# Fused GroupNorm, gated sparsifier and residual kernel: PSUM initialisation, DMA reload waits and conditional-branch synchronisation

A Trainium2 kernel in raw Bass, reviewed for correctness before it was run.

## The reference

~~~python
import numpy as np
import jax
import jax.numpy as jnp
def _softmax(x, axis=-1):
    return jax.nn.softmax(x, axis=axis)
def _gelu(x):
    return jax.nn.gelu(x, approximate=True)
def _silu(x):
    return jax.nn.silu(x)
def _sigmoid(x):
    return jax.nn.sigmoid(x)
def _layernorm(x, axis=-1, eps=1e-5):
    m = jnp.mean(x, axis=axis, keepdims=True)
    v = jnp.var(x, axis=axis, keepdims=True)
    return (x - m) / jnp.sqrt(v + eps)
def _scatter_add(tgt, idx, src, axis=0):
    return tgt.at[idx].add(src)
def _segment_sum(src, seg, n):
    return jax.ops.segment_sum(src, seg, n)
kernel_name = 'mk_conv_preact_d1_conv_nchw512_abde29'
def setup_inputs(seed: int = 0):
    np.random.seed(seed)
    _w = jnp.asarray
    def _rec_inputs():
        import jax
        import jax.numpy as jnp
        _gk = jax.random.key(seed)
        x = -8.268e-05 + 0.9999 * jax.random.normal(jax.random.fold_in(_gk, 1), (32, 512, 56, 56), jnp.float32)
        return x
    x = _rec_inputs()
    def _L0_conv_setup():
        import jax, jax.numpy as jnp
        import numpy as np
        B, C, H, W = (32, 512, 56, 56)
        key = jax.random.key(seed)
        k1, k2, k3 = jax.random.split(key, 3)
        x = jax.random.normal(k1, (B, C, H, W), dtype=jnp.float32)
        scale = 1.0 / np.sqrt(C)
        W1 = jax.random.normal(k2, (C, C), dtype=jnp.float32) * scale
        W3 = jax.random.normal(k3, (C, C), dtype=jnp.float32) * scale
        return {'x': x, 'W1': W1, 'W3': W3}
    _L0_conv_all = _L0_conv_setup()
    _L0_conv_in = {k: v for k, v in _L0_conv_all.items() if k in ('W1', 'W3', )}
    del _L0_conv_all
    return {
        "x": x,
        "L0_conv_W1": _L0_conv_in["W1"],
        "L0_conv_W3": _L0_conv_in["W3"],
    }
def reference(x, L0_conv_W1, L0_conv_W3):
    import jax
    import jax.numpy as jnp
    def _L0_conv_ref(x, W1, W3):
        import jax, jax.numpy as jnp
        import numpy as np
        B, C, H, W = (32, 512, 56, 56)
        x = jax.nn.relu(x)
        avg_region = jnp.mean(x, axis=(2, 3), keepdims=True)
        peak_region = jnp.max(x, axis=(2, 3), keepdims=True)
        x = jnp.where(peak_region - avg_region < 0.5, 0.0, x)
        cmax = jnp.max(x, axis=1, keepdims=True)
        cmean = jnp.mean(x, axis=1, keepdims=True)
        bb = 1.0 - jnp.exp(-jnp.abs(cmax - cmean))
        x = bb * x
        x_max = jnp.max(x, axis=(2, 3), keepdims=True)
        pooled = jnp.mean(x, axis=(2, 3))
        control1 = jax.nn.sigmoid(pooled @ W1.T)[:, :, None, None]
        control3 = jax.nn.relu(pooled @ W3.T)
        control3 = jnp.where(control3 < 1.0, 1.2, control3)[:, :, None, None]
        thres = control1 * control3 * x_max
        return jnp.where(x < thres, 0.0, x)
    def _gn(v, G=32, eps=1e-5):
        B_, C_, H_, W_ = v.shape
        g = v.reshape(B_, G, C_ // G, H_, W_)
        m = jnp.mean(g, axis=(2, 3, 4), keepdims=True)
        s = jnp.var(g, axis=(2, 3, 4), keepdims=True)
        return ((g - m) / jnp.sqrt(s + eps)).reshape(v.shape)
    def _ln_c(v, eps=1e-6):
        m = jnp.mean(v, axis=1, keepdims=True)
        s = jnp.var(v, axis=1, keepdims=True)
        return (v - m) / jnp.sqrt(s + eps)
    def _ln_t(v, eps=1e-5):
        m = jnp.mean(v, axis=-1, keepdims=True)
        s = jnp.var(v, axis=-1, keepdims=True)
        return (v - m) / jnp.sqrt(s + eps)
    def _to_tokens(v):
        B_, C_, H_, W_ = v.shape
        return v.reshape(B_, C_, H_ * W_).transpose(0, 2, 1)
    def _from_tokens(t, like):
        B_, C_, H_, W_ = like.shape
        return t.transpose(0, 2, 1).reshape(B_, C_, H_, W_)
    x = x + _L0_conv_ref(_gn(x), L0_conv_W1, L0_conv_W3)
    return x
_drawn_inputs = setup_inputs
def setup_inputs(seed=0):
    import zlib
    import numpy as np
    out = dict(_drawn_inputs(seed))
    spreads = {}
    factors = {'L0_conv_W3': 7.162}
    for name, (base, spread) in spreads.items():
        noise = np.random.default_rng([zlib.crc32(name.encode()), seed]).standard_normal(out[name].shape)
        drawn = base * np.exp(spread * noise) if base else spread * noise
        out[name] = jnp.asarray(drawn.astype(out[name].dtype))
    for name, factor in factors.items():
        out[name] = (out[name] * factor).astype(out[name].dtype)
    return out
~~~

## The kernel before

This version read memory that it had not written, or went out of bounds:

~~~text
RuntimeError: Attempt to read data for psum tensor ps_rows (id: 2) accessed memory that's partially uninitialized
~~~

~~~python
from contextlib import ExitStack
import concourse.bass as bass
from concourse import mybir
F32 = mybir.dt.float32
BF16 = mybir.dt.bfloat16
I32 = mybir.dt.int32
ALU = mybir.AluOpType
ACT = mybir.ActivationFunctionType
AX = mybir.AxisListType
P = 128
GROUPS = 32
GN_EPS = 1e-5
PEAK_MARGIN = 0.5
CONTROL_FLOOR = 1.0
CONTROL_DEFAULT = 1.2
CHUNK = 392
BLOCK = 98
SUBSET = 128
BN_CHUNK = 448
SHARED = 2
class Sample:
    def __init__(self, i, parity):
        self.i, self.parity = i, parity
    def count(self, per_sample, upto):
        return self.i * (2 * per_sample) + (self.parity * per_sample + upto)
    def slot_count(self, upto):
        return self.i * 16 + 16 * upto
    def next(self):
        return Sample(self.i, 1) if self.parity == 0 else Sample(self.i + 1, 0)
class Steps:
    def __init__(self, eng, sem, sample, per_sample):
        self.eng, self.sem, self.sample, self.per_sample = eng, sem, sample, per_sample
        self.done = 0
    def step(self, ins):
        self.done += 1
        ins.then_inc(self.sem, 1)
    def wait(self, back=0):
        self.eng.wait_ge(self.sem, self.sample.count(self.per_sample, self.done - back))
def gated_sparsifier(nc, x, w1, w3, out):
    B, C, H, W = x.shape
    HW = H * W
    T = C // P
    TA = T - SHARED
    Q = HW // CHUNK
    J = CHUNK // BLOCK
    NBLK = Q * J
    BANKS = Q // 4
    NG = 4
    GC = Q // NG
    GPIX = GC * CHUNK
    POOLED_GROUPS = [(0, 2), (2, 3), (3, 4)]
    NPOOL = len(POOLED_GROUPS)
    HALF = HW // 2
    NBN = HW // BN_CHUNK
    PER_GROUP = C // GROUPS
    assert T == 4 and Q == 8 and HW == Q * CHUNK and CHUNK == J * BLOCK and B % 2 == 0
    assert NBN * BN_CHUNK == HW
    x_tiles = x.rearrange("b (t p) h w -> b p t (h w)", p=P)
    out_tiles = out.rearrange("b (t p) h w -> b p t (h w)", p=P)
    with ExitStack() as ctx:
        def sb(name, shape, dt=F32):
            return ctx.enter_context(nc.sbuf_tensor(name, shape, dt))
        def ps(name, shape):
            return ctx.enter_context(nc.psum_tensor(name, shape, F32))
        def sem(name):
            return ctx.enter_context(nc.semaphore(name))
        xs = sb("xs", [P, 2, T, HW])
        rs = sb("rs", [P, SHARED + 2 * TA, HW])
        mx = sb("mx", [P, HW])
        wt = sb("wt", [P, 2, T, C])
        ident = sb("ident", [P, P])
        group_avg = sb("group_avg", [P, P])
        chan_avg = sb("chan_avg", [P, 32])
        ones = sb("ones", [P, 1])
        row_pick = sb("row_pick", [P, 4])
        part_pick = sb("part_pick", [P, 2])
        ident_bf = sb("ident_bf", [P, P], BF16)
        cmean_rows = sb("cmean_rows", [P, BANKS, CHUNK])
        control_sb = cmean_rows[0:64, :, :].rearrange("p b f -> p (b f)")[:, 0:C]
        half_neg = sb("half_neg", [P, T])
        bnst = sb("bnst", [P, SHARED, NBN, 6])
        bnag = sb("bnag", [P, SHARED, 2])
        bnsq = sb("bnsq", [P, SHARED])
        st = sb("st", [P, 2, T])
        gst = sb("gst", [P, 2, T])
        gsq = sb("gsq", [P, T])
        gvar = sb("gvar", [P, T])
        geps = sb("geps", [P, T])
        rstd = sb("rstd", [P, T])
        mrs = sb("mrs", [P, T])
        shift = sb("shift", [P, T])
        rsum = sb("rsum", [P, T])
        peak = sb("peak", [P, T])
        margin = sb("margin", [P, T])
        least = sb("least", [P, 1])
        fails = sb("fails", [P, 1])
        flag = sb("flag", [1, 1], I32)
        fpeak = sb("fpeak", [P, T])
        fmargin = sb("fmargin", [P, T])
        keep = sb("keep", [P, T])
        cmax = sb("cmax", [P, NBLK])
        diff = sb("diff", [P, NBLK])
        negdiff = sb("negdiff", [P, NBLK])
        expd = sb("expd", [P, NBLK])
        bb = sb("bb", [P, NBLK])
        bb_rest = sb("bb_rest", [P, NBLK])
        bb_parts = sb("bb_parts", [P, 3, NBLK], BF16)
        ymax_parts = sb("ymax_parts", [P, T, NG])
        ymax = sb("ymax", [P, T])
        pooled = sb("pooled", [P, T, NPOOL])
        logits = sb("logits", [P, 2 * T])
        exp_neg = sb("exp_neg", [P, T])
        den = sb("den", [P, T])
        control1 = sb("control1", [P, T])
        c3_high = sb("c3_high", [P, T])
        c3_low = sb("c3_low", [P, T])
        control3 = sb("control3", [P, T])
        control = sb("control", [P, T])
        thres = sb("thres", [P, T])
        ps_pix = ps("ps_pix", [P, 4, 512])
        ps_rows = ps("ps_rows", [P, BANKS, 512])
        ps_small = ps("ps_small", [P, 512])
        ps_group = ps("ps_group", [P, 512])
        ps_cols = ps_small[0:BLOCK, 0:NBLK]
        ps_control = ps_small[:, 64:64 + 2 * T].rearrange("p (m t) -> p m t", t=T)
        ps_count = ps_small[0:1, 128:129]
        x_loaded = [[sem(f"x_loaded_{p}_{t}") for t in range(T)] for p in range(2)]
        x_stored = [[sem(f"x_stored_{p}_{t}") for t in range(T)] for p in range(2)]
        w_loaded = [sem("w1_loaded"), sem("w3_loaded")]
        settled = {e: sem(f"settled_{n}") for n, e in
                   (("pe", nc.tensor), ("dve", nc.vector), ("pool", nc.gpsimd))}
        const_step = sem("const_step")
        const_step_pool = sem("const_step_pool")
        mrs_ready = sem("mrs_ready")
        consts_ready = sem("consts_ready")
        ones_ready = sem("ones_ready")
        w_turned = sem("w_turned")
        wt_ready = sem("wt_ready")
        act_step = sem("act_step")
        stats_act = sem("stats_act")
        stats_dve = sem("stats_dve")
        group_sums = sem("group_sums")
        group_copied = sem("group_copied")
        pool_step = sem("pool_step")
        affine_ready = sem("affine_ready")
        relu_done = sem("relu_done")
        fails_ready = sem("fails_ready")
        count_ready = sem("count_ready")
        flag_ready = sem("flag_ready")
        mask_step = sem("mask_step")
        r_final = sem("r_final")
        rows_tried = sem("rows_tried")
        rows_final = sem("rows_final")
        rows_copied = sem("rows_copied")
        cols_ready = sem("cols_ready")
        max_half = sem("max_half")
        turned = sem("turned")
        cmax_part = sem("cmax_part")
        negdiff_ready = sem("negdiff_ready")
        expd_ready = sem("expd_ready")
        bb_ready = sem("bb_ready")
        bb_rows = sem("bb_rows")
        gated = sem("gated")
        pooled_ready = sem("pooled_ready")
        control_rows = sem("control_rows")
        control_copied = sem("control_copied")
        control_ready = sem("control_ready")
        logits_ready = sem("logits_ready")
        exp_neg_ready = sem("exp_neg_ready")
        dve_step = sem("dve_step")
        kept = sem("kept")
        added_dve = sem("added_dve")
        added_pool = sem("added_pool")
        def slot(parity, t):
            return t if t < SHARED else SHARED + TA * parity + (t - SHARED)
        def r_tile(s, t):
            return rs[:, slot(s.parity, t), :]
        DVE_CREDIT = 1
        POOL_CREDIT = 2 * (T - 1)
        def wait_r_slot_free(eng, s, t):
            if t == 0:
                eng.wait_ge(added_dve, s.count(1, 1))
            elif t == 1:
                eng.wait_ge(added_pool, s.count(T - 1, T - 1 + 1))
            else:
                eng.wait_ge(added_pool, s.count(T - 1, t))
        def wait_added(eng, s, t):
            if t == 0:
                eng.wait_ge(added_dve, s.count(1, 1 + DVE_CREDIT))
            else:
                eng.wait_ge(added_pool, s.count(T - 1, t + POOL_CREDIT))
        ADD_ORDER = [1, 0, 2, 3]
        RELU_ORDER = [2, 3, 1, 0]
        def wait_loaded(eng, s, t):
            eng.wait_ge(x_loaded[s.parity][t], s.slot_count(1))
        def each_sample(eng, body):
            with eng.Fori(0, B // 2 - 1) as i:
                for parity in range(2):
                    body(Sample(i, parity), True, True)
            for parity in range(2):
                body(Sample(B // 2 - 1, parity), parity == 0, False)
        def settle(eng):
            eng.sem_inc(settled[eng], 1)
        block = ctx.enter_context(nc.Block())
        @block.sync
        def _(sp):
            def load(s, t):
                sp.dma_start(xs[:, s.parity, t, :], x_tiles[bass.ds(s.i * 2 + s.parity, 1), :, t, :]
                             .rearrange("b p f -> (b p) f")).then_inc(x_loaded[s.parity][t], 16)
            def store(s, t):
                wait_added(sp, s, t)
                sp.dma_start(out_tiles[bass.ds(s.i * 2 + s.parity, 1), :, t, :]
                             .rearrange("b p f -> (b p) f"), xs[:, s.parity, t, :]
                             ).then_inc(x_stored[s.parity][t], 16)
            for t in range(T):
                load(Sample(0, 0), t)
            for m, w in enumerate((w1, w3)):
                sp.dma_start(rs[:, slot(1, SHARED + m), 0:T * C].rearrange("p (k c) -> p k c", k=T),
                             w.rearrange("(k p) c -> p k c", p=P)).then_inc(w_loaded[m], 16)
            for t in range(T):
                load(Sample(0, 1), t)
            def reload(s, t):
                sp.wait_ge(x_stored[s.parity][t], s.slot_count(1))
                load(Sample(s.i + 1, s.parity), t)
            def sample(s, _, has_second_next):
                for n, t in enumerate(ADD_ORDER):
                    store(s, t)
                    if has_second_next and n >= 1:
                        reload(s, ADD_ORDER[n - 1])
                if has_second_next:
                    reload(s, ADD_ORDER[-1])
            each_sample(sp, sample)
            for parity in range(2):
                for t in range(T):
                    sp.wait_ge(x_stored[parity][t], 16 * (B // 2))
        @block.tensor
        def _(pe):
            def channel_mean_tile(s, t, last_sem):
                for q in range(Q):
                    b, k = q // 4, q % 4
                    mm = pe.matmul(ps_rows[32 * k:32 * k + 32, b, 0:CHUNK], chan_avg[:, :],
                                   r_tile(s, t)[:, CHUNK * q:CHUNK * (q + 1)],
                                   start=(t == RELU_ORDER[0]), stop=(t == RELU_ORDER[-1]), skip_group_check=True,
                                   tile_position=(0, 32 * k))
                if last_sem is not None:
                    mm.then_inc(last_sem, 1)
            order = RELU_ORDER
            def group_stats(s):
                pe.wait_ge(stats_act, s.count(TA, TA))
                pe.wait_ge(stats_dve, s.count(1, 1))
                pe.matmul(ps_group[:, 0:2 * T], group_avg[:, :], st[:, :, :].rearrange("p a t -> p (a t)"),
                          start=True, stop=True).then_inc(group_sums, 1)
            def channel_mean_first(s):
                for n, t in enumerate(order[:-1]):
                    pe.wait_ge(relu_done, s.count(T, n + 1))
                    channel_mean_tile(s, t, None)
            pe.wait_ge(consts_ready, 1)
            pe.wait_ge(ones_ready, 1)
            for m in range(2):
                pe.wait_ge(w_loaded[m], 16)
                for k in range(T):
                    n = T * m + k
                    if n >= 4:
                        pe.wait_ge(wt_ready, n - 3)
                    for c in range(T):
                        mm = pe.transpose(ps_pix[:, n % 4, P * c:P * (c + 1)],
                                          rs[:, slot(1, SHARED + m), C * c + P * k:C * c + P * (k + 1)],
                                          ident[:, :])
                    mm.then_inc(w_turned, 1)
            group_stats(Sample(0, 0))
            channel_mean_first(Sample(0, 0))
            def sample(s, has_next, _):
                pe.wait_ge(fails_ready, s.count(1, 1))
                pe.matmul(ps_count, fails[:, :], ones[:, :], start=True, stop=True).then_inc(count_ready, 1)
                channel_mean_tile(s, order[-1], rows_tried)
                pe.wait_ge(flag_ready, s.count(1, 1))
                settle(pe)
                open_channels = pe.value_load(flag[0:1, 0:1], min_val=0, max_val=P)
                with pe.If(open_channels > 0):
                    pe.wait_ge(r_final, s.count(1, 1))
                    for n, t in enumerate(order):
                        channel_mean_tile(s, t, rows_final if n == T - 1 else None)
                with pe.Else():
                    pe.sem_inc(rows_final, 1)
                pe.wait_ge(rows_copied, s.count(1, 1))
                for b in range(BANKS):
                    for j in range(J):
                        first = 4 * J * b + j
                        mm = pe.matmul(ps_cols[:, first:first + 3 * J + 1:J],
                                       cmean_rows[:, b, BLOCK * j:BLOCK * (j + 1)], row_pick[:, :],
                                       start=True, stop=True)
                mm.then_inc(cols_ready, 1)
                for part in range(4):
                    if part % 2 == 0:
                        pe.wait_ge(max_half, s.count(2, part // 2 + 1))
                    if part >= 2:
                        pe.wait_ge(cmax_part, s.count(4, part - 1))
                    for n in range(8):
                        blk = 8 * part + n
                        mm = pe.transpose(ps_pix[0:BLOCK, 2 * (part % 2) + n // 4, P * (n % 4):P * (n % 4 + 1)],
                                          mx[:, BLOCK * blk:BLOCK * (blk + 1)], ident[:, :])
                    mm.then_inc(turned, 1)
                pe.wait_ge(bb_ready, s.count(1, 1))
                for g in range(NG):
                    if g >= 2:
                        pe.wait_ge(gated, s.count(NG * T, T * (g - 1)))
                    for n in range(GC * J):
                        blk = GC * J * g + n
                        for part in range(3):
                            mm = pe.matmul(ps_pix[:, 2 * (g % 2) + n // J, BLOCK * (n % J):BLOCK * (n % J + 1)],
                                           bb_parts[0:BLOCK, part, blk:blk + 1].to_broadcast([BLOCK, P]),
                                           ident_bf[0:BLOCK, 0:BLOCK], start=(part == 0), stop=(part == 2))
                    mm.then_inc(bb_rows, 1)
                for k in range(T):
                    pe.wait_ge(pooled_ready, s.count(T, k + 1))
                    for m in range(2):
                        mm = pe.matmul(ps_rows[32 * m:32 * m + NPOOL, 0, :], pooled[:, k, :], wt[:, m, k, :],
                                       start=(k == 0), stop=(k == T - 1), skip_group_check=True,
                                       tile_position=(0, 32 * m))
                mm.then_inc(control_rows, 1)
                pe.wait_ge(control_copied, s.count(1, 1))
                for c in range(T):
                    mm = pe.matmul(ps_control[:, :, c], control_sb[:, P * c:P * (c + 1)], part_pick[0:64, :],
                                   start=True, stop=True)
                mm.then_inc(control_ready, 1)
                if has_next:
                    group_stats(s.next())
                    channel_mean_first(s.next())
            each_sample(pe, sample)
        @block.scalar
        def _(act):
            def stats(s, t):
                steps = Steps(act, act_step, s, TA)
                steps.done = t - SHARED
                wait_loaded(act, s, t)
                wait_r_slot_free(act, s, t)
                steps.step(act.activation(r_tile(s, t), xs[:, s.parity, t, :], ACT.Square,
                                          scale=float(HW) ** -0.5, accum_out=st[:, 1, t:t + 1]))
                steps.wait()
                act.activation(r_tile(s, t), xs[:, s.parity, t, :], ACT.Identity,
                               scale=1.0 / HW, accum_out=st[:, 0, t:t + 1]).then_inc(stats_act, 1)
            def copy_group(s):
                act.wait_ge(group_sums, s.count(1, 1))
                act.activation(gst[:, :, :].rearrange("p a t -> p (a t)"), ps_group[:, 0:2 * T],
                               ACT.Identity).then_inc(group_copied, 1)
            def relu(s):
                act.wait_ge(affine_ready, s.count(1, 1))
                for t in RELU_ORDER:
                    if t < SHARED:
                        wait_r_slot_free(act, s, t)
                    act.activation(r_tile(s, t), xs[:, s.parity, t, :], ACT.Relu, bias=shift[:, t:t + 1],
                                   scale=rstd[:, t:t + 1], accum_out=rsum[:, t:t + 1]).then_inc(relu_done, 1)
            for t in range(SHARED, T):
                stats(Sample(0, 0), t)
            copy_group(Sample(0, 0))
            relu(Sample(0, 0))
            act.wait_ge(wt_ready, 2 * T)
            def sample(s, has_next, _):
                act.wait_ge(rows_tried, s.count(1, 1))
                act.wait_ge(rows_final, s.count(1, 1))
                act.activation(cmean_rows[:, :, :], ps_rows[:, :, 0:CHUNK], ACT.Identity).then_inc(rows_copied, 1)
                act.wait_ge(negdiff_ready, s.count(1, 1))
                act.activation(expd[0:BLOCK, :], negdiff[0:BLOCK, :], ACT.Exp).then_inc(expd_ready, 1)
                if has_next:
                    stats(s.next(), 2)
                for part, (g0, g1) in enumerate(POOLED_GROUPS):
                    for t in range(T):
                        act.wait_ge(gated, s.count(NG * T, T * (g1 - 1) + t + 1))
                        y = r_tile(s, t)[:, GPIX * g0:GPIX * g1]
                        ins = act.activation(y, y, ACT.Identity, accum_out=pooled[:, t, part:part + 1])
                        if part == NPOOL - 1:
                            ins.then_inc(pooled_ready, 1)
                act.wait_ge(control_rows, s.count(1, 1))
                act.activation(control_sb, ps_rows[0:64, 0, :], ACT.Identity).then_inc(control_copied, 1)
                act.wait_ge(logits_ready, s.count(1, 1))
                act.activation(exp_neg[:, :], logits[:, 0:T], ACT.Exp, scale=-1.0).then_inc(exp_neg_ready, 1)
                if has_next:
                    stats(s.next(), 3)
                    copy_group(s.next())
                    relu(s.next())
            each_sample(act, sample)
        @block.vector
        def _(dve):
            MASK_STEPS = 7
            DVE_STEPS = 21
            dve.memset(chan_avg[:, :], 1.0 / C)
            dve.memset(half_neg[:, :], -0.5)
            dve.memset(ones[:, :], 1.0).then_inc(ones_ready, 1)
            def bn_chunks(s, t, chunks):
                for c in chunks:
                    ins = dve.bn_stats(bnst[:, t, c, :], xs[:, s.parity, t, BN_CHUNK * c:BN_CHUNK * (c + 1)])
                return ins
            def stats_part(s, n):
                per = SHARED * NBN
                cut = [0, 6, per]
                for u in range(cut[n], cut[n + 1]):
                    if u % NBN == 0:
                        wait_loaded(dve, s, u // NBN)
                    ins = bn_chunks(s, u // NBN, [u % NBN])
                return ins
            def stats_close(s, steps, ins):
                steps.step(ins)
                steps.wait()
                settle(dve)
                for t in range(SHARED):
                    ins = dve.bn_aggr(bnag[:, t, :], bnst[:, t, :, :].rearrange("p c s -> p (c s)"))
                steps.step(ins)
                steps.wait()
                dve.tensor_copy(st[:, 0, 0:SHARED], bnag[:, :, 0])
                steps.step(dve.tensor_tensor(bnsq[:, :], bnag[:, :, 0], bnag[:, :, 0], ALU.mult))
                steps.wait()
                dve.tensor_tensor(st[:, 1, 0:SHARED], bnsq[:, :], bnag[:, :, 1], ALU.add).then_inc(stats_dve, 1)
            first = Sample(0, 0)
            steps = Steps(dve, const_step, first, 0)
            for n in range(2):
                ins = stats_part(first, n)
            stats_close(first, steps, ins)
            for n in range(2 * T):
                dve.wait_ge(w_turned, n + 1)
                dve.tensor_copy(wt[:, n // T, n % T, :], ps_pix[:, n % 4, :]).then_inc(wt_ready, 1)
            dve.sem_inc(added_dve, DVE_CREDIT)
            def mask_channels(s):
                masks = Steps(dve, mask_step, s, MASK_STEPS)
                dve.wait_ge(rows_tried, s.count(1, 1))
                for t in range(T):
                    ins = dve.tensor_reduce(fpeak[:, t:t + 1], r_tile(s, t), AX.X, ALU.max)
                masks.step(ins)
                masks.wait()
                masks.step(dve.scalar_tensor_tensor(fmargin[:, :], rsum[:, :], -1.0 / HW, fpeak[:, :],
                                                    ALU.mult, ALU.add))
                masks.wait()
                masks.step(dve.tensor_scalar(keep[:, :], fmargin[:, :], PEAK_MARGIN, None, ALU.is_ge))
                masks.wait()
                for t in range(T):
                    ins = dve.tensor_scalar(r_tile(s, t), r_tile(s, t), keep[:, t:t + 1], None, ALU.mult)
                masks.step(ins)
                masks.wait()
                return masks
            def sample(s, has_next, _):
                steps = Steps(dve, dve_step, s, DVE_STEPS)
                nxt = s.next() if has_next else None
                dve.wait_ge(relu_done, s.count(T, T))
                a = slot(s.parity, SHARED)
                dve.tensor_reduce(peak[:, 0:SHARED], rs[:, 0:SHARED, 0:SUBSET], AX.X, ALU.max)
                steps.step(dve.tensor_reduce(peak[:, SHARED:T], rs[:, a:a + TA, 0:SUBSET], AX.X, ALU.max))
                steps.wait()
                steps.step(dve.scalar_tensor_tensor(margin[:, :], rsum[:, :], -1.0 / HW, peak[:, :],
                                                    ALU.mult, ALU.add))
                steps.wait()
                steps.step(dve.tensor_reduce(least[:, :], margin[:, :], AX.X, ALU.min))
                steps.wait()
                dve.tensor_scalar(fails[:, :], least[:, :], PEAK_MARGIN, None, ALU.is_lt
                                  ).then_inc(fails_ready, 1)
                def max_step(n, h, after):
                    cols = slice(HALF * h, HALF * (h + 1))
                    prev = r_tile(s, 0) if n == 0 else mx[:, :]
                    if n > 0:
                        after.wait(back=1)
                    return dve.tensor_tensor(mx[:, cols], prev[:, cols], r_tile(s, n + 1)[:, cols], ALU.max)
                steps.step(max_step(0, 0, steps))
                dve.wait_ge(count_ready, s.count(1, 1))
                dve.tensor_copy(flag[:, :], ps_count).then_inc(flag_ready, 1)
                steps.step(max_step(0, 1, steps))
                steps.step(max_step(1, 0, steps))
                steps.step(max_step(1, 1, steps))
                dve.wait_ge(flag_ready, s.count(1, 1))
                settle(dve)
                open_channels = dve.value_load(flag[0:1, 0:1], min_val=0, max_val=P)
                with dve.If(open_channels > 0):
                    masks = mask_channels(s)
                    for n in range(2):
                        for h in range(2):
                            ins = max_step(n, h, masks)
                            if (n, h) == (1, 1):
                                ins.then_inc(r_final, 1)
                            else:
                                masks.step(ins)
                    dve.wait_ge(r_final, s.count(1, 1))
                    assert masks.done == MASK_STEPS
                with dve.Else():
                    dve.sem_inc(mask_step, MASK_STEPS)
                    dve.sem_inc(r_final, 1)
                steps.wait()
                dve.wait_ge(r_final, s.count(1, 1))
                for h in range(2):
                    cols = slice(HALF * h, HALF * (h + 1))
                    dve.tensor_tensor(mx[:, cols], mx[:, cols], r_tile(s, T - 1)[:, cols], ALU.max
                                      ).then_inc(max_half, 1)
                for part in range(4):
                    dve.wait_ge(turned, s.count(4, part + 1))
                    b = 2 * (part % 2)
                    ins = dve.tensor_reduce(
                        cmax[0:BLOCK, 8 * part:8 * (part + 1)],
                        ps_pix[0:BLOCK, b:b + 2, :].rearrange("p b (n c) -> p (b n) c", c=P), AX.X, ALU.max)
                    ins.then_inc(cmax_part, 1)
                dve.wait_ge(cmax_part, s.count(4, 4))
                dve.wait_ge(cols_ready, s.count(1, 1))
                steps.step(dve.tensor_tensor(diff[0:BLOCK, :], cmax[0:BLOCK, :], ps_cols, ALU.subtract))
                steps.wait()
                dve.scalar_tensor_tensor(negdiff[0:BLOCK, :], diff[0:BLOCK, :], -1.0, diff[0:BLOCK, :],
                                         ALU.mult, ALU.min).then_inc(negdiff_ready, 1)
                if has_next:
                    stats_part(nxt, 0)
                dve.wait_ge(expd_ready, s.count(1, 1))
                def cols_of(a):
                    return a[0:BLOCK, :]
                dve.tensor_scalar(cols_of(bb), cols_of(expd), -1.0, 1.0, ALU.mult, ALU.add)
                steps.step(dve.tensor_scalar(bb_parts[0:BLOCK, 0, :], cols_of(expd), -1.0, 1.0,
                                             ALU.mult, ALU.add))
                steps.wait()
                dve.tensor_tensor(cols_of(bb_rest), cols_of(bb), bb_parts[0:BLOCK, 0, :], ALU.subtract)
                steps.step(dve.tensor_tensor(bb_parts[0:BLOCK, 1, :], cols_of(bb), bb_parts[0:BLOCK, 0, :],
                                             ALU.subtract))
                steps.wait()
                dve.tensor_tensor(bb_parts[0:BLOCK, 2, :], cols_of(bb_rest), bb_parts[0:BLOCK, 1, :],
                                  ALU.subtract).then_inc(bb_ready, 1)
                for g in range(NG):
                    dve.wait_ge(bb_rows, s.count(NG, g + 1))
                    settle(dve)
                    b = 2 * (g % 2)
                    for t in range(T):
                        y = r_tile(s, t)[:, GPIX * g:GPIX * (g + 1)].rearrange("p (b f) -> p b f", f=CHUNK)
                        dve.tensor_tensor_reduce(out=y, in0=y, in1=ps_pix[:, b:b + 2, 0:CHUNK], scale=1.0,
                                                 scalar=0.0, op0=ALU.mult, op1=ALU.max,
                                                 accum_out=ymax_parts[:, t, g:g + 1]).then_inc(gated, 1)
                if has_next:
                    stats_close(nxt, steps, stats_part(nxt, 1))
                else:
                    dve.sem_inc(dve_step, 3)
                    steps.done += 3
                dve.wait_ge(gated, s.count(NG * T, NG * T))
                steps.step(dve.tensor_reduce(ymax[:, :], ymax_parts[:, :, :], AX.X, ALU.max))
                dve.wait_ge(control_ready, s.count(1, 1))
                dve.tensor_scalar(logits[:, 0:T], ps_control[:, 0, :], 1.0 / HW, None, ALU.mult
                                  ).then_inc(logits_ready, 1)
                steps.step(dve.tensor_scalar(logits[:, T:2 * T], ps_control[:, 1, :], 1.0 / HW, None, ALU.mult))
                steps.wait()
                dve.scalar_tensor_tensor(c3_high[:, :], logits[:, T:2 * T], CONTROL_FLOOR,
                                         logits[:, T:2 * T], ALU.is_ge, ALU.mult)
                steps.step(dve.tensor_scalar(c3_low[:, :], logits[:, T:2 * T], CONTROL_FLOOR, CONTROL_DEFAULT,
                                             ALU.is_lt, ALU.mult))
                steps.wait()
                steps.step(dve.tensor_tensor(control3[:, :], c3_high[:, :], c3_low[:, :], ALU.add))
                dve.wait_ge(exp_neg_ready, s.count(1, 1))
                steps.step(dve.tensor_scalar(den[:, :], exp_neg[:, :], 1.0, None, ALU.add))
                steps.wait()
                steps.step(dve.reciprocal(control1[:, :], den[:, :]))
                steps.wait()
                steps.step(dve.tensor_tensor(control[:, :], control1[:, :], control3[:, :], ALU.mult))
                steps.wait()
                steps.step(dve.tensor_tensor(thres[:, :], control[:, :], ymax[:, :], ALU.mult))
                steps.wait()
                def keep_tile(t):
                    r = r_tile(s, t)
                    return dve.scalar_tensor_tensor(r, r, thres[:, t:t + 1], r, ALU.is_ge, ALU.mult
                                                    ).then_inc(kept, 1)
                keep_tile(ADD_ORDER[0])
                keep_tile(ADD_ORDER[1])
                keep_tile(ADD_ORDER[2])
                xt = xs[:, s.parity, 0, :]
                dve.wait_ge(kept, s.count(T, 2))
                dve.tensor_tensor(xt, xt, r_tile(s, 0), ALU.add).then_inc(added_dve, 1)
                keep_tile(ADD_ORDER[3])
                assert steps.done == DVE_STEPS, steps.done
            each_sample(dve, sample)
        @block.gpsimd
        def _(pool):
            POOL_STEPS = 4
            pool.memset(ident[:, :], 0.0)
            pool.memset(row_pick[:, :], 0.0)
            pool.memset(part_pick[:, :], 0.0)
            pool.memset(group_avg[:, :], 1.0 / PER_GROUP).then_inc(const_step_pool, 1)
            pool.wait_ge(const_step_pool, 1)
            pool.affine_select(out=ident[:, :], in_=ident[:, :], compare_op=ALU.not_equal, fill=1.0, base=0,
                               pattern=[[-1, P]], channel_multiplier=1)
            pool.affine_select(out=row_pick[:, :], in_=row_pick[:, :], compare_op=ALU.not_equal, fill=1.0,
                               base=0, pattern=[[-32, 4]], channel_multiplier=1)
            blocks = group_avg[:, :].rearrange("p (g c) -> p g c", c=PER_GROUP)
            pool.affine_select(out=blocks, in_=blocks, compare_op=ALU.is_ge, fill=0.0, base=0,
                               pattern=[[-PER_GROUP, P // PER_GROUP], [0, PER_GROUP]], channel_multiplier=1
                               ).then_inc(const_step_pool, 1)
            pool.wait_ge(const_step_pool, 2)
            for n in range(NPOOL):
                pool.affine_select(out=part_pick[:, :], in_=part_pick[:, :], compare_op=ALU.not_equal, fill=1.0,
                                   base=-n, pattern=[[-32, 2]], channel_multiplier=1
                                   ).then_inc(const_step_pool, 1)
                pool.wait_ge(const_step_pool, 3 + n)
            pool.tensor_copy(ident_bf[:, :], ident[:, :])
            pool.affine_select(out=blocks, in_=blocks, compare_op=ALU.is_ge, fill=0.0, base=PER_GROUP - 1,
                               pattern=[[PER_GROUP, P // PER_GROUP], [0, PER_GROUP]], channel_multiplier=-1
                               ).then_inc(consts_ready, 1)
            pool.sem_inc(added_pool, POOL_CREDIT)
            pool.wait_ge(ones_ready, 1)
            def affine(s):
                steps = Steps(pool, pool_step, s, POOL_STEPS)
                pool.wait_ge(group_copied, s.count(1, 1))
                steps.step(pool.tensor_tensor(gsq[:, :], gst[:, 0, :], gst[:, 0, :], ALU.mult))
                steps.wait()
                steps.step(pool.tensor_tensor(gvar[:, :], gst[:, 1, :], gsq[:, :], ALU.subtract))
                steps.wait()
                settle(pool)
                steps.step(pool.tensor_scalar(geps[:, :], gvar[:, :], 0.0, GN_EPS, ALU.max, ALU.add))
                steps.wait()
                pool.tensor_tensor(rstd[:, :], geps[:, :], half_neg[:, :], ALU.pow).then_inc(pool_step, 1)
                steps.done += 1
                steps.wait()
                pool.tensor_tensor(mrs[:, :], gst[:, 0, :], rstd[:, :], ALU.mult).then_inc(mrs_ready, 1)
                pool.wait_ge(mrs_ready, s.count(1, 1))
                settle(pool)
                pool.tensor_scalar(shift[:, :], mrs[:, :], -1.0, 1.0, ALU.mult, ALU.mult
                                   ).then_inc(affine_ready, 1)
                assert steps.done == POOL_STEPS
            affine(Sample(0, 0))
            def sample(s, has_next, _):
                if has_next:
                    affine(s.next())
                for t in range(1, T):
                    pool.wait_ge(kept, s.count(T, ADD_ORDER.index(t) + 1))
                    xt = xs[:, s.parity, t, :]
                    pool.tensor_tensor(xt, xt, r_tile(s, t), ALU.add).then_inc(added_pool, 1)
            each_sample(pool, sample)
_INS = ["x", "L0_conv_W1", "L0_conv_W3"]
def kernel(**inputs):
    import numpy as np
    import concourse.bacc as bacc
    from concourse.bass_utils import run_bass_kernel_spmd
    nc = bacc.Bacc("TRN2", target_bir_lowering=False, num_devices=1)
    arrays, args = {}, []
    for name in _INS:
        a = np.ascontiguousarray(inputs[name])
        arrays[f"in_{name}"] = a
        args.append(nc.dram_tensor(f"in_{name}", a.shape, mybir.dt.from_np(a.dtype), kind="ExternalInput").ap())
    shape = inputs["x"].shape
    args.append(nc.dram_tensor("out_0", shape, F32, kind="ExternalOutput").ap())
    gated_sparsifier(nc, *args)
    r = run_bass_kernel_spmd(nc, [arrays], core_ids=[0])
    return r.results[0]["out_0"]
~~~

## The change

The kernel streams 32 samples through a two-deep pipeline. For each sample it computes GroupNorm, ReLU, a peak mask, a channel-contrast gate, pooled control logits through two weight matrices, and a thresholded residual add. This revision gives the part of the `ps_rows` bank that ScalarE copies as control rows a defined value, by zeroing it once during set-up. It also adds a sequencer step between the store wait and the next load of the same `xs` slot. A wait inside the masking branch goes, because the same wait follows the branch.

~~~diff
--- before.py
+++ after.py
@@ -127,9 +127,9 @@
         x_loaded = [[sem(f"x_loaded_{p}_{t}") for t in range(T)] for p in range(2)]
         x_stored = [[sem(f"x_stored_{p}_{t}") for t in range(T)] for p in range(2)]
         w_loaded = [sem("w1_loaded"), sem("w3_loaded")]
         settled = {e: sem(f"settled_{n}") for n, e in
-                   (("pe", nc.tensor), ("dve", nc.vector), ("pool", nc.gpsimd))}
+                   (("pe", nc.tensor), ("dve", nc.vector), ("pool", nc.gpsimd), ("sp", nc.sync))}
         const_step = sem("const_step")
         const_step_pool = sem("const_step_pool")
         mrs_ready = sem("mrs_ready")
         consts_ready = sem("consts_ready")
@@ -220,8 +220,9 @@
             for t in range(T):
                 load(Sample(0, 1), t)
             def reload(s, t):
                 sp.wait_ge(x_stored[s.parity][t], s.slot_count(1))
+                settle(sp)
                 load(Sample(s.i + 1, s.parity), t)
             def sample(s, _, has_second_next):
                 for n, t in enumerate(ADD_ORDER):
                     store(s, t)
@@ -383,8 +384,9 @@
         def _(dve):
             MASK_STEPS = 7
             DVE_STEPS = 21
             dve.memset(chan_avg[:, :], 1.0 / C)
+            dve.memset(ps_rows[0:64, 0, :], 0.0)
             dve.memset(half_neg[:, :], -0.5)
             dve.memset(ones[:, :], 1.0).then_inc(ones_ready, 1)
             def bn_chunks(s, t, chunks):
                 for c in chunks:
@@ -474,9 +476,8 @@
                             if (n, h) == (1, 1):
                                 ins.then_inc(r_final, 1)
                             else:
                                 masks.step(ins)
-                    dve.wait_ge(r_final, s.count(1, 1))
                     assert masks.done == MASK_STEPS
                 with dve.Else():
                     dve.sem_inc(mask_step, MASK_STEPS)
                     dve.sem_inc(r_final, 1)
~~~

## The check

The check is the build for the chip, then a run in the instruction-level simulator with its race detector on. The run must end, and the outputs must be finite and agree with the reference within bounds. The ways it can end:

A. it passes
B. a data race: two accesses to the same memory (SBUF, PSUM or DRAM) that nothing orders, a PSUM bank conflict among them
C. a semaphore race: a wait that different increments can meet, or an increment or clear that is not ordered with a wait and can change what the wait sees
D. deadlock or hang: instructions wait on each other for ever, whether the build finds the cycle, the simulator stops, or the run times out
E. NaN or inf turns up in an output or on the way
F. wrong values: finite, but they differ from the reference by more than the check allows
G. a read of memory that was never written or still holds another tile's data, or an access out of bounds
H. the build refuses the kernel: no space, an operand or instruction that the hardware rules do not allow, or a check of the builder such as low-precision accumulation
I. the chip stops the program with an error

## The review, before the run

**The earlier failure.** `act.activation(control_sb, ps_rows[0:64, 0, :])` reads 64 partitions by 512 columns.
- The channel-mean matmuls use `chan_avg` with M=32 and fill columns 0..391 of every quadrant.
- The control matmuls write only rows 0..2 and 32..34, but across all 512 columns.
- Columns 392..511 of rows 3..31 and 35..63 had no writer. `dve.memset(ps_rows[0:64, 0, :], 0.0)` covers exactly that hole.

The stale rows are finite, and `part_pick` multiplies them by 0.

**Order of the memset.** It precedes `dve.memset(ones...).then_inc(ones_ready, 1)` in the in-order DVE stream. PE runs `pe.wait_ge(ones_ready, 1)` before its first matmul, so there is no PSUM bank conflict.

**Written-bits.** Later `start=True` matmuls clear bits, not data (the Trainium skill, PSUM page). The strided `ps_cols` matmuls already depend on this: each start clears the bits of columns written before it. DVE reads all 32 columns ahead of the old failure point. The two control groups sit in different quadrants, so neither start disturbs the other.

**Removed wait.** Inside `dve.If`, the last `max_step` still increments `r_final`. After the branch, `steps.wait()` and `dve.wait_ge(r_final, ...)` precede the final max. `masks.done` is still 7, and Else adds 7.

**`settle(sp)`.** It increments a new semaphore that nobody waits on, 4×30 = 120 times. About 68 semaphores are used out of the 256 on the core, of which some are reserved. The x_stored wait still precedes the load.

**Slot credits.** For sample n:
- t=0: `added_dve >= n+1` with credit 1 means n real adds.
- t=1: `added_pool >= 3n+4` with credit 6 means 3(n-1)+1 adds.
- t≥2: `3n+t` minus 6 means 3(n-2)+t adds, which matches the double-buffered slots.
- Stores wait for the full credit plus their own add.

**x slots.** Each (parity, t) pair has its own load and store semaphores with one DMA in flight. Loads run load → add → store → `x_stored` → reload. Loop reloads reach i=15, and the final SP waits are 16·16 = 256.

**DVE steps.** There are 7 through the max, 1 diff, 2 bb parts, 3 stats, then ymax, logits, c3, control3, den, reciprocal, control and thres, for 21. In the last sample, `sem_inc(dve_step, 3)` follows the settled `bb_rows` waits, so step 10 has landed.

**PSUM reuse.**
- `ps_pix`: `cmax_part >= part-1` and `gated >= 4(g-1)` protect the alternating bank pairs.
- `ps_rows`: `rows_copied` and `control_copied` hold PE back.
- `ps_small`: `flag_ready`, `bb_ready` and the next `fails_ready` order the DVE reads before PE's rewrites.
- `ps_group`: the next write follows PE's `relu_done` waits.

**Cross-sample SBUF.**
- `control_sb` aliases `cmean_rows`. Its PE readers finish before `control_rows`, and the next overwrite follows `rows_tried`.
- `rsum`, `rstd`, `shift`, `st` and `gst` are ordered through group_sums → group_copied → affine_ready.
- ScalarE's in-place pooled pass precedes `keep_tile` through `pooled_ready` and `control_ready`.

**Deadlock.** Pool's `affine(next)` needs `group_copied(next)`. That needs stats whose slots were freed by sample n-1, so no cycle appears. ReLU of tiles 1 and 0 waits for this sample's adds, which need DVE's `thres` and, on Pool, come after `affine(next)`.

**Numerics.** bb is split into three bf16 parts and summed in fp32 PSUM. Squares, means and pooled sums stay fp32. A few pixels may flip at `is_ge thres` from rounding of about 1e-6. A channel crossing `CONTROL_FLOOR` is very unlikely. With normal data, the 128-pixel peak test practically never opens the mask branch.

**Least trusted place.** The stretch after `control_copied` and the loop-carried hand-overs deserve the least trust, because the previous version stopped in sample 0 before reaching them. The mixed sequencer and engine increments on `dve_step`, `added_pool` and `rows_final` are the likeliest thing for a detector to dislike. Each comes from a single engine in a fixed order, with its earlier engine increments waited for before a `sem_inc`.

A 0.76, B 0.06, C 0.05, D 0.03, E 0.01, F 0.04, G 0.03, H 0.01, I 0.01

Forecast: A

## The result

The version passed the check.

## Why

**The hole in `ps_rows`.** The earlier run decides this place. It stopped on `ps_rows` as "partially uninitialized".
- ScalarE reads that tensor twice per sample. `ps_rows[:, :, 0:CHUNK]` is fully covered: the channel-mean matmuls write 32 rows per quadrant and 392 columns in both banks.
- `ps_rows[0:64, 0, :]` was not. The control matmuls fill 512 columns of rows 0..2 and 32..34 only. Columns 392..511 of rows 3..31 and 35..63 had no writer.
- `dve.memset(ps_rows[0:64, 0, :], 0.0)` writes the whole region that is read. Neither other edit touches `ps_rows`, so the memset is what removed the error.
- The padding rows stay harmless: `part_pick` holds 1 only at rows 0..2 for one column and 32..34 for the other.

Zeroing `[0:32]` alone would have left rows 35..63 and the same error.

**Order of the memset against TensorE.** It stands before `dve.memset(ones[:, :], 1.0).then_inc(ones_ready, 1)` on one in-order engine, and TensorE runs `pe.wait_ge(ones_ready, 1)` before its first transpose or matmul. A second chain agrees. The first write of `ps_rows` needs `relu_done`, which goes back through `affine_ready`, `group_copied` and `group_sums` to `stats_dve`. The same memset inside each sample with no wait could have met TensorE's accumulation in that bank.

**The zeros persist.** A `start=True` matmul clears bits and not data, and only the control matmuls reach columns 392..511, in six rows. One memset therefore serves all 32 samples, and the pass agrees.

**The removed wait.** On the masking side the last `max_step` still carries `ins.then_inc(r_final, 1)`; on the other side `dve.sem_inc(r_final, 1)` does. `dve.wait_ge(r_final, s.count(1, 1))` after the branch covers both. `mask_step` advances by 7 either way: four steps in `mask_channels` and three maxima, against `dve.sem_inc(mask_step, MASK_STEPS)`. Moving the Else increment to 6 would leave a later masking sample waiting for a count never reached.

**Slot reuse in `rs`.** For tile 0 of sample n, `added_dve` must reach n+1, of which 1 is credit, so n adds are real. For tile 1 the value is 3n+4 less 6, the first Pool add of sample n-1. For tiles 2 and 3 it is 3(n-2)+t, the add of the sample two back, which suits slots doubled by parity. A `POOL_CREDIT` of 7 would let ReLU overwrite a tile before its add.

**No cycle between Pool and ScalarE.** Pool runs `affine(s.next())` before the adds of `s`. It needs `stats(s.next(), 2)` and `(…, 3)`, whose slots depend on adds of the previous sample. Of ScalarE's work for `s.next()`, only ReLU of tiles 1 and 0 needs the adds of `s`, and ScalarE reaches it after `affine_ready`.

**What is not settled.**
- `settle(sp)` sits behind `x_stored`. The earlier version stopped before any add, so it never reached a reload. Whether the kernel passes without that line: not run.
- The masking branch needs a maximum over 128 pixels less than 0.5 above the mean. With ReLU of a unit normal (mean about 0.4) that is about 0.816^128, or 5e-12, per channel, about 1e-7 over 16384 channels. The branch body was almost certainly not run, so the pass says little about the removed wait on that side.
- The three edits were made together; no run separates them.

## On a chip

The Trainium skill's PSUM page says that nothing resets PSUM data between programs within one process, so the memset also matters on a chip, where leftover bits in the padding rows could be NaN and survive the multiplication by 0. The ScalarE page measures `exp` off by up to 165 ULP, so a few pixels near `thres` may fall on the other side of `is_ge` than with an exact `exp`. No chip run is shown.

## The review in hindsight

The forecast was right. The deciding step was to work out which part of `ps_rows[0:64, 0, :]` had no writer (columns 392..511 of rows 3..31 and 35..63) and then to follow the new memset to `ones_ready`. Having closed the known failure, it went on to the code after `control_copied`, which no run had yet reached, and checked the credits and the 21 steps with numbers that hold.

There are small flaws. "covers exactly that hole" is too narrow: the memset covers the whole 64 by 512 region, and its extra part is overwritten later. "About 68 semaphores" should be 64, which changes nothing. Step 10 is closed by the `steps.wait()` before the third `bb_parts` write, more directly than by the `bb_rows` waits it named. It also noted that the mask branch is practically never taken, but did not connect this to the removed wait inside that branch, which a pass therefore hardly tests.

## What to carry to other kernels

When a read covers a rectangle of PSUM that several matmuls fill in part, list the rows and columns each one writes and take them away from the rectangle; what is left needs a writer even if a later multiplication by 0 discards it. Before relying on one zeroing at set-up, check that no later instruction writes that part and that the zeroing is ordered before other engines use the bank; `start=True` itself clears bits and not data. When a fix removes an early stop, check the code behind that stop as if it were new, and keep apart what the pass ran from a branch the data never opens.
